# A change to a kernel

A Trainium2 kernel in raw Bass. Each change is traced through the code before it is run; then its result is given, and at the end why.

## The inputs

From the reference program:

~~~python
kernel_name = 'mk_flamingo_gated_d2_seqx_r4_995c9c'
~~~

The reference program's inputs, by name, type and shape:

~~~text
x: float32 [8, 256, 512]
ctx_2048: float32 [8, 256, 512]
g_xattn: float32 [2]
g_ffn: float32 [2]
L0_xattn_ssm_kernel: float32 [32, 512]
L0_xattn_D: float32 [32]
L0_ffn_w1: float32 [2048, 512]
L0_ffn_b1: float32 [2048]
L0_ffn_w2: float32 [512, 2048]
L0_ffn_b2: float32 [512]
L1_xattn_theta_w: float32 [128, 256]
L1_xattn_theta_b: float32 [128]
L1_xattn_phi_w: float32 [128, 256]
L1_xattn_phi_b: float32 [128]
L1_xattn_g_w: float32 [128, 256]
L1_xattn_g_b: float32 [128]
L1_xattn_ln_gamma: float32 [128, 512]
L1_xattn_ln_beta: float32 [128, 512]
L1_xattn_out_w: float32 [256, 128]
L1_xattn_out_b: float32 [256]
L1_ffn_w1: float32 [2048, 512]
L1_ffn_g1: float32 [512]
L1_ffn_w2: float32 [2048, 512]
L1_ffn_g2: float32 [512]
L1_ffn_w3: float32 [512, 2048]
L1_ffn_g3: float32 [2048]
~~~

## The kernel

This version passes the check below. Parts that the changes do not touch are left out, as marked.

~~~python
from contextlib import ExitStack, contextmanager
import concourse.bass as bass
from concourse import mybir
F32 = mybir.dt.float32
BF16 = mybir.dt.bfloat16
I16 = mybir.dt.int16
ALU = mybir.AluOpType
ACT = mybir.ActivationFunctionType
AX = mybir.AxisListType.X
RED = bass.bass_isa.ReduceOp
ds = bass.ds
P = 128
# ... lines 13 to 20 left out
    def done(self, ins):
        ins.then_inc(self.sem, 1)
        self.k += 1
    def wait(self):
        self.eng.wait_ge(self.sem, self.base + self.k)
    @contextmanager
    def loop(self, times, per):
        outer, before = self.base, self.k
# ... lines 29 to 33 left out
def flamingo_gated_block(nc, x_d, ctx_d, g_xattn_d, g_ffn_d, ssm_d, D_d, fw1_d, fb1_d, fw2_d, fb2_d,
                         theta_w_d, theta_b_d, phi_w_d, phi_b_d, g_w_d, g_b_d, gamma_d, beta_d,
                         out_w_d, out_b_d, bw1_d, bg1_d, bw2_d, bg2_d, bw3_d, bg3_d, out_d):
    NB, DM, L = x_d.shape
# ... lines 38 to 42 left out
    LB = L // P
    FT = FF // P
    G = 4
    NG = NT // G
# ... lines 47 to 56 left out
    with ExitStack() as ctx:
# ... lines 58 to 62 left out
        arena = sb("arena", [P, 176 * KB])
# ... lines 64 to 79 left out
        hid = cut(0, NG * FT * L).rearrange("p (q f n) -> p q f n", q=NG, f=FT)
        order2 = [(q + 2) % NG for q in range(NG)]
        xqT = cut(128, 4096, BF16).rearrange("p (k n) -> p k n", k=LB)
        fw1T = cut(144, 4096, BF16).rearrange("p (k f) -> p k f", k=LB)
        fw2T = cut(160, 4096, BF16).rearrange("p (f o) -> p f o", f=FT)
        hq = cut(128, 8192, BF16).rearrange("p (s f n) -> p s f n", s=2, f=FT)
# ... lines 86 to 116 left out
        prod, half = [[m.rearrange("p (r n) -> p r n", r=ROWS) for m in (turn[:, a:a + ROWS * 32], turn[:, a + 1024:a + 1024 + ROWS * 32])]
                      for a in (0, 2048)]
        w2i = turn[:, 2048:3072].bitcast(I16)
        w2b = turn[:, 3072:4096].bitcast(BF16)
        hqi2 = turn[:, 0:2048].bitcast(I16).rearrange("p (s n) -> p s n", s=2)
        tmp2 = turn[:, 2048:2048 + 2 * L].rearrange("p (s n) -> p s n", s=2)
        tmp3 = tmp2
        identf = sb("identf", [P, P])
        identb = sb("identb", [P, P], BF16)
        mean_w = sb("mean_w", [P, P])
        mhalf = sb("mhalf", [P, G])
        eps_ln = sb("eps_ln", [P, G])
        rms_w = sb("rms_w", [P, 4])
        gates = sb("gates", [P, 4])
        tg = sb("tg", [P, 4])
        b1n = cut(142, P)[0:FT, :]
        kpad = cut(132, KLEN)[0:HEADS, :]
        kern = cut(138, L)[0:HEADS, :]
        dcol = sb("dcol", [HEADS, 1])
        b1 = sb("b1", [P, FT])
        sw1 = sb("sw1", [P, FT])
        iw1 = sb("iw1", [P, FT])
        sw2 = sb("sw2", [P, LB])
        iw2 = sb("iw2", [P, LB])
        sw2b = sb("sw2b", [P, L])
        gated = sw2b[:, 0:P]
        diag = sw2b.rearrange("p (c n) -> p c n", c=LB)
        b2b = sb("b2b", [P, L])
        bn2 = sb("bn2", [P, 2, G, 6])
        mv2 = sb("mv2", [P, 2, G, 2])
        ve = sb("ve", [P, G])
        rstd2 = sb("rstd2", [P, 2, G])
        bn, mv, rstd = bn2[:, 0], mv2[:, 0], rstd2[:, 0]
        nmean = sb("nmean", [P, G])
        shift2 = sb("shift2", [P, 2, G])
        neg1 = sb("neg1", [P, G])
        warm = sb("warm", [P, 1])
        amax = sb("amax", [P, NT])
        am1 = sb("am1", [P, 2])
        amg = sb("amg", [P, 2])
        sx = sb("sx", [P, 2])
        isx = sb("isx", [P, 2])
        s1 = sb("s1", [P, FT])
        hmax = sb("hmax", [P, NT + G - 1])
        late = sb("late", [P, 2048])
        wT3 = late[:, 0:8 * P].rearrange("p (n k) -> p n k", n=8)
        gamma = late[:, 1024:1536]
        beta = late[:, 1536:2048]
        raw2 = [late[:, :], turn[:, 0:2048]]
        tint = late[:, :].bitcast(I16).rearrange("p (s n) -> p s n", s=4)
        wraw = [cut(112 + 4 * c, 2 * L) for c in range(4)]
        wint = cut(138, 1024).bitcast(I16).rearrange("p (s n) -> p s n", s=2)
        traw = [cut(160 + 4 * c, 2 * L) for c in range(4)]
        TC, WC = 3 * FF * L // (2 * P * L), FF * L // (2 * P * L)
        w3raw = turn[:, 3072:4096].rearrange("p (n k) -> p n k", n=8)
        cols3 = sb("cols3", [P, 4])
        gbb = sb("gbb", [P, LAT])
        asum = sb("asum", [P, 3, FT // 2])
        scol = sb("scol", [P, 3])
        smean = sb("smean", [P, 3])
        inv_s = sb("inv_s", [P, 3])
        ath = sb("ath", [P, 3])
        sm = sb("sm", [P, 12])
        nmx = sb("nmx", [P, 4])
        rsum = sb("rsum", [P, 4])
        rrec = sb("rrec", [P, 4])
        q4 = sb("q4", [P, 36])
        dn_scale = sb("dn_scale", [P, 4])
        up_scale = sb("up_scale", [P, 4, 2])
        ps = ctx.enter_context(nc.psum_tensor("ps", [P, 8, 512], F32))
        def bank_bf(b, n=1):
            return ps[:, b:b + n, :].rearrange("p b n -> p (b n)").bitcast(BF16)
        kpad_d = nc.dram_tensor("kpad_d", [HEADS, KLEN], F32, kind="Internal").ap()
        w1_d = nc.dram_tensor("w1_d", [FF * L], I16, kind="Internal").ap()
        tern_d = nc.dram_tensor("tern_d", [3, FF * L], I16, kind="Internal").ap()
        xq_d = nc.dram_tensor("xq_d", [2, P, 2 * L], BF16, kind="Internal").ap()
        hq_d = nc.dram_tensor("hq_d", [2, P, FF], BF16, kind="Internal").ap()
        x1_d = nc.dram_tensor("x1_d", [P, NT, L], F32, kind="Internal").ap()
        names = """consts_set small_in gate_in k_in d_added k_stored
        w2_scaled w2_used w2b_ready w2T_made w2T_out w1_max sw_ready iw_ready w1_used w1_in w1_ready b1_tr b1_out xn1_ready
# ... lines 197 to 203 stand in the diff
        stat_in stat_done nvar_ready rsx_ready ln_ready relu_done wt_done x3_done
        st4 r4_ready xc_ready xg_ready qs_ready qi_ready qb_ready xq_stored upa_done upb_done
        sil_done h_done sq_done r5_ready hg_done qs3_ready hqi3_ready hqb_ready hq_stored hT_tr hT_out dn_done fin_done
        stored dve_steps pool_steps tanh_done swd_ready swb_made swb_out""".split()
        S = {n: sem(n) for n in names}
        w2_in = [sem(f"w2_in{s}") for s in range(2)]
        traw_in = [sem(f"traw_in{s}") for s in range(4)]
        w1_raw = [sem(f"w1_raw{s}") for s in range(4)]
        w1_out = [sem(f"w1_out{s}") for s in range(2)]
        tint_out = [sem(f"tint_out{s}") for s in range(4)]
        toep_in = [sem(f"toep_in{s}") for s in range(2)]
        rows_in = [sem(f"rows_in{g}") for g in range(NG)]
        c_in = [sem(f"c_in{g}") for g in range(NG)]
        xT_in = [sem(f"xT_in{s}") for s in range(2)]
        hT_in = [sem(f"hT_in{s}") for s in range(2)]
        block = ctx.enter_context(nc.Block())
        def bcast_rows(ap, n):
            return bass.AP(ap.tensor, ap.offset, [[0, P], [1, n]])
        order1 = [t for half in range(TB) for t in range(half, NT, TB)]
        def sums_of(h):
            return range(2 * h - 4, 2 * h - 2) if 2 <= h < 14 else ()
        W1_LOAD, W1_REDUCE, W1_SCALE, W1_INVERT, W1_QUANT = 3, 5, 8, 9, 10
        def w1_at(step, h):
            n = h - step
            return (n // 2,) if n >= 0 and n % 2 == 0 and n // 2 < WC else ()
        def values_of(h):
            return range(12 * (h - 16) // 7, 12 * (h - 15) // 7) if 16 <= h < 30 else ()
        stream = [item for h in range(HEADS) for item in
                  [("sum", k) for k in sums_of(h)] + [("value", k) for k in values_of(h)] + [("w1", n) for n in w1_at(W1_QUANT, h)]]
        streamed = [item for item in stream if item[0] != "w1"]
        place = {item: m for m, item in enumerate(streamed)}
        FIRST_TURN = 20
        dve_adds = [NT - 4, NT - 2]
        act_copies = [n for n in range(NT // 2, NT) if n not in dve_adds]
        def x1_made(eng, n):
            if n in dve_adds:
                eng.wait_ge(S["x1_dve"], 2 + NT // 2 + dve_adds.index(n) + 1)
            else:
                eng.wait_ge(S["x1_out"], act_copies.index(n) + 1)
        def xn1_of(t):
            return xn1[t % 2][:, t // 2, :]
        def xn1_rows(t, n):
            a, b = xn1
            return bass.AP(a.tensor, a.offset + t // 2 * L, [list(a.ap[0]), [L, n // 2], [b.offset - a.offset, 2], [1, L]])
        def w1_chunk(n):
            return (fw1_d.rearrange("(n s p) k -> n p s k", s=2, p=P)[n],
                    w1_d.rearrange("(n s p k) -> n p s k", s=2, p=P, k=L)[n])
        def halves(m):
            return m.rearrange("p (s k) -> p s k", s=2)
        def xn0_made(eng, n):
            if n >= NT // 2:
                eng.wait_ge(S["xn0_act"], n - NT // 2 + 5)
            elif n % G < 2:
                eng.wait_ge(S["xn0_act"], n - 2 * (n // G) + 1)
            else:
                eng.wait_ge(S["xn0_dve"], n - 2 * (n // G) - 1)
        q_order = (0, 1, 2, 3, 6, 7, 4, 5)
        late_ctx = NT // 2
        def backwards(row):
            return bass.AP(row.tensor, row.offset + P - 1, [list(row.ap[0]), [P, LB], [-1, P]])
        def up_banks(t, c):
            if isinstance(t, int) and t < 2:
                return 3 + c % 2, 5 + c % 2
            return ((3, 5), (4, 6), (0, 1), (3, 5))[c]
        def w2T_place(c):
            return fw2T[:, :, c * P:(c + 1) * P], bank_bf(4 + 2 * (c % 2), 2).rearrange("p (f o) -> p f o", f=FT)
        @block.sync
        def _(sp):
            sp.dma_start(kern, ssm_d).then_inc(S["k_in"], 16)
            sp.dma_start(dcol[:, :], D_d.rearrange("(h o) -> h o", o=1)).then_inc(S["k_in"], 16)
            def tiles_of(g):
                t = order1[G * g]
                return slice(t, t + TB * (G - 1) + 1, TB)
            def load_x(g):
                sp.dma_start(x_res[:, tiles_of(g), :], x_rows[:, tiles_of(g), :]).then_inc(rows_in[g], 16)
            def load_ctx(g):
                sp.dma_start(ctx_nat[:, G * g:G * g + G, :], ctx_rows[:, tiles_of(g), :]).then_inc(c_in[g], 16)
            load_ctx(0)
            load_ctx(1)
            load_x(0)
# ... lines 284 to 358 left out
            for g in range(NG):
                sp.wait_ge(S["hqi_ready"], g + 1)
                if g == 0:
                    sp.wait_ge(S["hq_ready"], 1)
                sp.dma_start(x_res[:, G * g:G * g + G, :], x1_d[:, G * g:G * g + G, :]).then_inc(rows_in[g], 16)
            sp.wait_ge(S["hqi_ready"], 8)
            sp.dma_start(ctx3[:, :, :], ctx_rows).then_inc(c_in[0], 16)
            sp.wait_ge(S["hqi_ready"], 16)
# ... lines 367 to 372 left out
            sp.wait_ge(S["mm2_done"], NT)
# ... lines 374 to 416 left out
        def _(pool):
# ... lines 418 to 421 left out
            pool.memset(identb[:, :], 0.0).then_inc(S["consts_set"], 1)
# ... lines 423 to 429 left out
            for m in (identf, identb):
# ... lines 431 to 512 left out
            pool.wait_ge(S["hmax_ready"], 1)
            pool.partition_all_reduce(amg[:, 1:2], am1[:, 1:2], P, RED.max).then_inc(S["hmax_all"], 1)
# ... lines 515 to 588 left out
        def _(act):
            act.nop().then_inc(S["gelu_done"], 4)
# ... lines 591 to 727 left out
            def quant_x(g):
# ... lines 729 to 731 left out
                act.activation(wqi[:, g % 2, 0:tiles * L].rearrange("p (b s l) -> p b s l", b=tiles // 2, s=2), xn1_rows(G * g, tiles),
                               ACT.Copy, scale=isx[:, 0:1]).then_inc(S["xqi_ready"], 1)
            def gelu(r, q, tiles):
                for f in tiles:
                    act.wait_ge(S["mm1_done"], FT * r + f + 1)
                    act.activation(hid[:, q, f, :], ps[:, f % 4, :],
                                   ACT.Gelu, bias=b1[:, f:f + 1], scale=s1[:, f:f + 1]).then_inc(S["gelu_done"], 1)
# ... lines 739 to 744 left out
            first, second = range(FT // 2), range(FT // 2, FT)
            gelu(0, 2, first)
# ... lines 747 to 771 left out
            def quant_h(r, n):
                act.wait_ge(S["sx2_ready"], 1)
                for c in range(4):
                    k = 4 * r + c
                    if k >= 2:
                        act.wait_ge(S["hq_ready"], k - 1)
                    tiles = 4 if k else 2
                    act.activation(hqi2[:, c % 2, 0:tiles * L],
                                   hid[:, r, 4 * c:4 * c + tiles, :].rearrange("p f n -> p (f n)"),
                                   ACT.Copy, scale=isx[:, 1:2]).then_inc(S["hqi_ready"], 1)
            quant_h(0, 0)
            for r in range(NG):
                if r + 1 < NG:
                    quant_h(r + 1, 0)
                for j in range(G):
                    k = G * r + j
                    act.wait_ge(S["mm2_done"], k + 1)
                    if k >= 2:
                        act.wait_ge(S["x2_done"], 4 + k - 1)
                    act.activation(tmp2[:, k % 2, :], ps[:, 2 * j, :], ACT.Copy).then_inc(S["a_out"], 1)
# ... lines 792 to 874 left out
            def h_squares(t, s, n):
                first, end = ((0, 3), (3, 4))[n]
                act.wait_ge(S["h_done"], 4 * t + end + 2)
                sl = slice(first * L, end * L)
# ... lines 879 to 922 left out
        def _(pe):
            pe.nop().then_inc(S["y_ready"], 2)
            pe.wait_ge(S["consts_set"], 10)
            def weight_T(up, src, dst):
                for n in range(16):
                    kk, j = n // 4, n % 4
                    at = j * L + kk * P if up else n * P
                    last = pe.transpose(dst[:, n * P:(n + 1) * P], src[:, at:at + P], identb[:, :])
# ... lines 931 to 990 left out
            for u in range(4):
                if u % 2 == 0:
                    pe.wait_ge(toep_in[u // 2], 16 * (HEADS // 8) + 16)
                else:
                    pe.wait_ge(S["q_out_act"], G + NT // 2)
                head(HEADS // 2 + u, u % 2, None)
            pe.wait_ge(S["o_done"], 2 + HEADS // 2)
            for h in range(FIRST_TURN, FIRST_TURN + NT // 2):
                u, b = h % 4, h - FIRST_TURN
                if u % 2 == 0:
                    pe.wait_ge(toep_in[u // 2], 16 * (h // 4) + 16)
                if b >= 2:
                    pe.wait_ge(S["x1_dve"], b + 1)
                head(h, h % 2, [qT[:, l * NB + b, 0:P] for l in range(LB)])
            for u in range(4):
                if u % 2 == 0:
                    pe.wait_ge(toep_in[u // 2], 16 * (HEADS // 4 - 1) + 16)
                if u < 2:
                    pe.wait_ge(S["x1_dve"], NT // 2 + u + 1)
                head(HEADS - 4 + u, u % 2, None)
            pe.wait_ge(S["prod_done"], HEADS + 1)
            for n in act_copies:
                if n == act_copies[G]:
                    pe.wait_ge(S["prod_done"], HEADS + 2)
                    pe.wait_ge(S["small_in"], 32)
                    pe.transpose(ps[:, 4, 0:FT], b1n, identf[0:FT, 0:FT]).then_inc(S["b1_tr"], 1)
                pe.matmul(ps[:, n % 8, :], identf[:, :], x_res[:, order1[n], :], start=True, stop=False)
            pe.wait_ge(S["gated_made"], 1)
            for n in range(NT // 2, NT):
                b = order1[n] // 2
                added = n in act_copies
                if n == NT // 2:
                    pe.wait_ge(S["b1_out"], 1)
                    pe.wait_ge(S["o_done"], HEADS + 2)
                for l in range(LB):
                    src = qT[:, l * NB + b, P:2 * P]
                    last = pe.matmul(ps[:, n % 8, l * P:(l + 1) * P], src, gated, start=not added, stop=not added or l == LB - 1)
                last.then_inc(S["back_tr"], 1)
            pe.wait_ge(S["x1_out"], len(act_copies))
            pe.wait_ge(S["x1_dve"], 2 + NT // 2 + len(dve_adds))
            def rows_T(g):
                pe.wait_ge(S["xqb_ready"], g + 1)
                if g >= 2:
                    pe.wait_ge(S["xq_out"], g - 1)
                dst = bank_bf(4 + 2 * (g % 2), 2)
                for n in range(16):
                    last = pe.transpose(dst[:, n * P:(n + 1) * P], wqb[:, g % 2, n * P:(n + 1) * P], identb[:, :])
                last.then_inc(S["xq_tr"], 1)
            def mm1(r, tiles):
                pe.wait_ge(S["xq_out"], r + 1)
                for f in tiles:
                    pe.wait_ge(S["gelu_done"], FT * r + f + 1)
                    for k in range(LB):
                        last = pe.matmul(ps[:, f % 4, :], fw1T[:, k, f * P:(f + 1) * P], xqT[:, k, ds(L * r, L)],
                                         start=(k == 0), stop=(k == LB - 1))
                    last.then_inc(S["mm1_done"], 1)
            rows_T(0)
            pe.wait_ge(S["w1_ready"], 4)
            mm1(0, range(G))
            rows_T(1)
            mm1(0, range(G, FT))
            mm1(1, range(FT // 2))
            rows_T(2)
            rows_T(3)
            mm1(1, range(FT // 2, FT))
            def w2_T(c, s):
                pe.wait_ge(S["w2b_ready"], c + 1)
                pe.wait_ge(S["w2T_out"], c + 1)
                weight_T(False, w2b, bank_bf(4 + 2 * s, 2)).then_inc(S["w2T_made"], 1)
            pe.wait_ge(S["xq_out"], NG)
            with pe.Fori(0, 2) as r:
                mm1(r + 2, range(4))
                w2_T(2 * r, 0)
                mm1(r + 2, range(4, 12))
                w2_T(2 * r + 1, 1)
                mm1(r + 2, range(12, FT))
            pe.wait_ge(S["gelu_done"], NG * FT + 4)
            pe.wait_ge(S["swd_ready"], 1)
            for c in range(LB):
                last = pe.matmul(ps[:, 1, c * P:(c + 1) * P], mean_w[:, :], diag[:, c, :], start=True, stop=True)
# ... lines 1071 to 1085 stand in the diff
                if c == 0:
                    pe.wait_ge(S["late_in"], 11 * 16)
                    for n in range(8):
                        last = pe.transpose(ps[:, 5 + 2 * (n // 4), (n % 4) * P:(n % 4 + 1) * P], w3raw[:, n, :], identf[:, :])
                    last.then_inc(S["w3_tr"], 1)
            for r in range(1, NG):
                pe.wait_ge(S["hq_ready"], 4 * r + 4)
                for j in range(G):
                    pe.wait_ge(S["x2_done"], G * r + j + 1)
                    for f in range(FT):
                        last = mm2(r, j, f)
                    last.then_inc(S["mm2_done"], 1)
            pe.wait_ge(S["x2_done"], NT + 1)
            pe.wait_ge(c_in[0], 32)
            def project(b, p):
                pe.wait_ge(S["x3_done"], 2 * b + 2)
                for d in range(2):
                    last = pe.matmul(ps[:, 0, :], wT3[:, d, :], ctx3[:, ds(2 * b + d, 1), :].rearrange("p a t -> p (a t)"),
                                     start=(d == 0), stop=(d == 1))
                last.then_inc(S["pj_ready"], 1)
                pe.wait_ge(S["xn3_ready"], b + 1)
                for d in range(2):
                    last = pe.matmul(ps[:, 1, :], wT3[:, 2 + d, :], xnb[:, p, d, :], start=(d == 0), stop=(d == 1))
                last.then_inc(S["pj_ready"], 1)
                if isinstance(b, int) and b == 0:
                    pe.wait_ge(S["x2_done"], NT + 2)
                else:
                    pe.wait_ge(S["gx_out"], b)
                if not (isinstance(b, int) and b <= 1):
                    pe.wait_ge(S["nvar_ready"], b - 1)
                for k in range(4):
                    for d in range(2):
                        last = pe.matmul(ps[:, 2, k * P:(k + 1) * P], xnb[:, p, d, k * P:(k + 1) * P], wT3[:, 4 + d, :],
                                         start=(d == 0), stop=(d == 1))
                last.then_inc(S["pj_ready"], 1)
            def scores(b, p):
                pe.wait_ge(S["th_out"], b + 1)
                for k in range(4):
                    if isinstance(b, int) and b == 0 and k % 2:
                        pe.wait_ge(S["x2_done"], NT + 3 + k // 2)
                    pe.matmul(ps[:, 3 + k, :], thT[:, p, k * P:(k + 1) * P], phx[:, p, :],
                              start=True, stop=True).then_inc(S["sc_ready"], 1)
            def prob_T(p, tb, k):
                return pe.transpose(ps[:, 3 + k, tb * P:(tb + 1) * P], prob[:, p, tb, k * P:(k + 1) * P], identf[:, :])
            def attn_body(b, p, nxt, prev):
                if nxt:
                    project(b + 1, 1 - p)
                    if prev:
                        out_proj(b - 1, b + 2)
                if nxt:
                    pe.wait_ge(S["pn_ready"], 4 * b + 4)
                    for k in range(4):
                        for tb in range(4):
                            last = prob_T(p, tb, k)
                        last.then_inc(S["pt_tr"], 1)
                else:
                    pe.wait_ge(S["exp_done"], 4 * b + 4)
                    for tb in range(4):
                        pe.wait_ge(S["pn_ready"], 4 * b + tb + 1)
                        for k in range(4):
                            last = prob_T(p, tb, k)
                            if tb == 3:
                                last.then_inc(S["pt_tr"], 1)
                if not nxt:
                    pe.wait_ge(S["ln_ready"], b)
                pe.wait_ge(S["gx_out"], b + 1)
                for k in range(4):
                    pe.wait_ge(S["pt_out"], 4 * b + k + 1)
                    last = pe.matmul(ps[:, 7, :], gx[:, p, k, :], probT[:, k, :], start=(k == 0), stop=(k == 3))
                last.then_inc(S["tx_done"], 1)
                if not nxt:
                    out_proj(b - 1, NB)
                if nxt:
                    scores(b + 1, 1 - p)
                if nxt:
                    pe.wait_ge(S["gx_out"], b + 2)
                    latent_mean(b)
            def latent_mean(b):
                pe.wait_ge(S["stat_in"], b + 1)
                pe.matmul(ps[:, 2, 0:2], mean_w[:, :], sm[:, 0:2], start=True, stop=True).then_inc(S["stat_done"], 1)
# ... lines 1166 to 1194 left out
            def hidden_T(t, n, parts, bank):
                per = FT // parts
                for f in range(per):
                    last = pe.transpose(bank_bf(bank)[:, f * P:(f + 1) * P], hqb[:, (per * n + f) * P:(per * n + f + 1) * P],
                                        identb[:, :])
                last.then_inc(S["hT_tr"], 1)
            def down(t, s, first, end):
                if first == 0:
                    pe.wait_ge(S["fin_done"], t + 1)
                for f in range(first, end):
# ... lines 1205 to 1243 left out
        def _(v):
# ... lines 1245 to 1249 left out
            v.nop().then_inc(S["x2_done"], 4)
# ... lines 1251 to 1367 left out
                dv.done(v.tensor_reduce(amax[:, n:n + 1], xn1_of(order1[n]), AX, ALU.max, apply_absolute_value=True))
            v.wait_ge(S["tanh_done"], 1)
            for h in range(HEADS // 2 - 1, HEADS):
                head(h, h % 2)
                w1_work(h)
                if h > FIRST_TURN and h <= FIRST_TURN + NT // 2:
                    back_stats(h - FIRST_TURN - 1)
                if FIRST_TURN <= h < FIRST_TURN + NT // 2:
                    back_add(h - FIRST_TURN)
                if HEADS - 4 <= h < HEADS - 1:
                    w1_widen(h - HEADS + 4)
            x = half[(HEADS - 1) % 2]
            v.wait_ge(S["prod_done"], HEADS + 2)
            dv.done(v.tensor_tensor(x[:, :, 0:16], x[:, :, 0:16], x[:, :, 16:32], ALU.add))
            dv.wait()
            v.tensor_tensor(qT[:, :, HD * (HEADS - 1):HD * HEADS], x[:, :, 0:8], x[:, :, 8:16], ALU.add).then_inc(S["o_done"], 1)
            v.wait_ge(S["b1_tr"], 1)
            v.tensor_copy(b1[:, :], ps[:, 4, 0:FT]).then_inc(S["b1_out"], 1)
            w1_widen(3)
            for n in range(NT // 2):
                largest(n)
            def x1_add(n):
                t = order1[n]
                v.wait_ge(S["back_tr"], n + 1 - NT // 2)
                v.tensor_tensor(x_res[:, t, :], ps[:, n % 8, :], x_res[:, t, :], ALU.add).then_inc(S["x1_dve"], 1)
            for g in range(2, NG):
                for n in dve_adds if g == NG - 1 else ():
                    x1_add(n)
                stats([x_res[:, order1[G * g + j], :] for j in range(G)], g, S["st1"], S["rs1"],
                      lambda j: x1_made(v, G * g + j))
            for n in range(NT // 2, NT):
                largest(n)
            dv.wait()
            v.tensor_reduce(am1[:, 0:1], amax[:, :], AX, ALU.max).then_inc(S["amax_ready"], 1)
            def tensor_scale(j, all_ready):
                v.wait_ge(all_ready, 1)
                dv.done(v.tensor_scalar(sx[:, j:j + 1], amg[:, j:j + 1], 1.0 / QMAX, QUANT_EPS, ALU.mult, ALU.max))
                dv.wait()
                return v.reciprocal(isx[:, j:j + 1], sx[:, j:j + 1])
            tensor_scale(0, S["amax_all"]).then_inc(S["sx_ready"], 1)
            v.wait_ge(S["sx_ready"], 1)
            dv.done(v.tensor_scalar(wqi[:, 0, 2 * L:4 * L].rearrange("p (b s l) -> p b s l", b=1, s=2), xn1_rows(2, 2), isx[:, 0:1], None,
                                    ALU.mult))
            dv.wait()
            v.tensor_copy(wqb[:, 0, 2 * L:4 * L], wqi[:, 0, 2 * L:4 * L])
            v.wait_ge(S["xqi_ready"], 1)
            v.tensor_copy(wqb[:, 0, 0:2 * L], wqi[:, 0, 0:2 * L]).then_inc(S["xqb_ready"], 1)
            v.tensor_scalar(s1[:, :], sw1[:, :], sx[:, 0:1], None, ALU.mult).then_inc(S["s1_ready"], 1)
            def rows_out(g):
                v.wait_ge(S["xq_tr"], g + 1)
                v.tensor_copy(xqT[:, :, g * L:(g + 1) * L].rearrange("p k (t n) -> p t k n", t=G),
                              bank_bf(4 + 2 * (g % 2), 2).rearrange("p (t k n) -> p t k n", t=G, k=LB)).then_inc(S["xq_out"], 1)
            def rows_widen(g):
                v.wait_ge(S["xqi_ready"], g + 1)
                if g >= 2:
                    v.wait_ge(S["xq_tr"], g - 1)
                v.tensor_copy(wqb[:, g % 2, :], wqi[:, g % 2, :]).then_inc(S["xqb_ready"], 1)
            hid_all = hid.rearrange("p q f n -> p (q f n)")
            def hid_max(n, first):
                v.wait_ge(S["gelu_done"], 4 * n + 4 + 4)
                dv.done(v.tensor_reduce(hmax[:, ds(n, 1)], hid_all[:, ds(first, 4 * L)], AX, ALU.max,
                                        apply_absolute_value=True))
            rows_out(0)
            rows_widen(1)
            rows_out(1)
            for n in range(4):
                hid_max(n, 4 * L * n + 2 * FT * L)
                if n == 2:
                    rows_widen(2)
            rows_widen(3)
            dv.done(v.tensor_scalar(ath[:, :], smean[:, :], -1.0, 1.0, ALU.mult, ALU.add))
            dv.wait()
            dv.done(v.reciprocal(ath[:, :], ath[:, :]))
            dv.done(v.tensor_scalar(smean[:, :], smean[:, :], 1.0, None, ALU.add))
            dv.wait()
            v.tensor_tensor(ath[:, :], ath[:, :], smean[:, :], ALU.mult).then_inc(S["btot_ready"], 1)
            def w2_scales(c):
                v.wait_ge(w2_in[c % 2], 16 * (c // 2) + 16)
                scales(sw2[:, c:c + 1], iw2[:, c:c + 1], raw2[c % 2], "w2_scaled")
            def w2_out(c):
# ... lines 1448 to 1459 stand in the diff
                    w2_out(n // 2)
                    w2_scales(n // 2 + 2)
                if n == 3:
                    dv.wait()
                    v.wait_ge(S["w2_scaled"], LB)
                    for c in range(LB):
                        last = v.tensor_scalar(diag[:, c, :], identf[:, :], sw2[:, c:c + 1], None, ALU.mult)
                    last.then_inc(S["swd_ready"], 1)
                if n == 4:
                    w2_out(2)
            for f in range(G):
                v.wait_ge(S["gelu_done"], NG * FT - G + f + 1 + 4)
                dv.done(v.tensor_reduce(hmax[:, NT - 1 + f:NT + f], hid[:, 1, FT - G + f, :], AX, ALU.max,
                                        apply_absolute_value=True))
            dv.wait()
# ... lines 1475 to 1484 stand in the diff
            v.tensor_scalar(sw2b[:, :], sw2b[:, :], sx[:, 1:2], tg[:, 2:3], ALU.mult, ALU.mult)
            def widen_h(q):
                for c in range(0 if q else 1, 4):
                    v.wait_ge(S["hqi_ready"], 4 * q + c + 1)
                    if q >= 2:
                        v.wait_ge(S["mm2_done"], G * (q - 1))
                    v.tensor_copy(hq[:, q % 2, 4 * c:4 * c + 4, :].rearrange("p f n -> p (f n)"),
                                  hqi2[:, c % 2, :]).then_inc(S["hq_ready"], 1)
            def to_residual(k):
                t = G * order2[k // G] + k % G
                if k % G == 0:
                    v.wait_ge(rows_in[order2[k // G]], 32)
                v.tensor_tensor(x_res[:, t, :], tmp2[:, k % 2, :], x_res[:, t, :], ALU.add).then_inc(S["x2_done"], 1)
            def attn_stats(b):
                for d in range(2):
                    last = v.bn_stats(bn[:, d, :], x_res[:, ds(2 * b + d, 1), :].rearrange("p a l -> p (a l)"))
                dv.done(last)
                dv.wait()
                settle()
                for d in range(2):
                    v.bn_aggr(mv[:, d, :], bn[:, d, :]).then_inc(S["st3"], 1)
            def attn_x(b, p):
                v.wait_ge(S["rs3"], b + 1)
                for d in range(2):
                    last = v.tensor_scalar(xnb[:, p, d, :], x_res[:, ds(2 * b + d, 1), :].rearrange("p a l -> p (a l)"),
                                           mv[:, d, 0:1], rstd[:, d:d + 1], ALU.subtract, ALU.mult)
                last.then_inc(S["xn3_ready"], 1)
            widen_h(0)
            w3 = ps[:, 5:8:2, :]
            v.wait_ge(S["w3_tr"], 1)
            v.tensor_scalar(wT3[:, 6:8, :].rearrange("p a b -> p (a b)"), w3[:, 1, 2 * P:], tg[:, 1:2], None, ALU.mult)
            v.tensor_copy(wT3[:, 0:4, :].rearrange("p a b -> p (a b)"), w3[:, 0, :])
            v.tensor_copy(wT3[:, 4:6, :].rearrange("p a b -> p (a b)"), w3[:, 1, 0:2 * P]).then_inc(S["w3_out"], 1)
            for q in range(NG):
                if q + 1 < NG:
                    widen_h(q + 1)
                for j in range(G):
                    k = G * q + j
                    v.wait_ge(S["a_out"], k + 1)
                    dv.done(v.tensor_tensor(tmp2[:, k % 2, :], ps[:, 2 * j + 1, :], tmp2[:, k % 2, :], ALU.add))
                    if j >= 1:
                        to_residual(k - 1)
                    dv.wait()
                    dv.done(v.tensor_tensor(tmp2[:, k % 2, :], tmp2[:, k % 2, :], sw2b[:, :], ALU.mult))
                    dv.wait()
                    if k == NT - 4:
                        attn_x(0, 0)
                    if k == NT - 3:
                        attn_stats(1)
                    if k == NT - 2:
                        attn_x(1, 1)
                to_residual(G * q + G - 1)
                if order2[q] == 0:
                    v.wait_ge(S["x2_done"], 4 + G * q + G)
                    attn_stats(0)
            v.wait_ge(S["ath_ready"], 1)
            dv.done(v.tensor_scalar(ath[:, :], ath[:, :], 0.5 / QMAX, None, ALU.mult))
            dv.wait()
            dv.done(v.tensor_scalar(ath[:, 2:3], ath[:, 2:3], tg[:, 3:4], None, ALU.mult))
            v.wait_ge(S["late_in"], 11 * 16)
            v.wait_ge(c_in[0], 32)
            dv.done(v.tensor_scalar(cols3[:, 2:4], cols3[:, 2:4], tg[:, 1:2], None, ALU.mult))
            dv.wait()
            v.wait_ge(S["x2_done"], NT + 4)
            def gx_copy(b, p):
                v.wait_ge(S["pj_ready"], 3 * b + 3)
                v.tensor_tensor(gx[:, p, :, :], ps[:, 2, :].rearrange("p (b l) -> p b l", b=4),
                                gbb[:, :].unsqueeze(1).to_broadcast([P, 4, LAT]), ALU.add).then_inc(S["gx_out"], 1)
            def row_max(b):
                for k in range(4):
                    v.wait_ge(S["sc_ready"], 4 * b + k + 1)
                    v.tensor_reduce(nmx[:, k:k + 1], ps[:, 3 + k, :], AX, ALU.max, negate=True).then_inc(S["mx_ready"], 1)
            def normalise(b, p):
                for k in range(4):
                    v.wait_ge(S["exp_done"], 4 * b + k + 1)
                    dv.done(v.reciprocal(rrec[:, k:k + 1], rsum[:, k:k + 1]))
                    dv.wait()
                    v.tensor_scalar(prob[:, p, k, :], prob[:, p, k, :], rrec[:, k:k + 1], None,
                                    ALU.mult).then_inc(S["pn_ready"], 1)
            def latent_stats(b):
# ... lines 1565 to 1790 left out
~~~

## The check

Each version is built for the chip and then run in the instruction-level simulator with its race detector on. The run must end, and the outputs must be finite and agree with the reference within bounds. A version can fail by a data race, a semaphore race, a deadlock, NaN or inf, wrong values, a read of memory that it has not written, or a refusal by the build. The simulator fills memory that was never written with NaN and refuses most reads of bytes that still belong to an earlier tile.

## Change 1, to the kernel above

~~~diff
--- before.py
+++ after.py
@@ -197,7 +197,7 @@
         c_tr c_out q_tr q_out_dve q_out_act st0 rs0 xn0_act xn0_dve
         kv_ready y_ready cd_ready qd_ready prod_done o_done tern_used
         gated_made back_tr x1_out x1_dve b2_ready xb_added st1 rs1 x1_saved amax_ready amax_all sx_ready s1_ready xqi_ready xqb_ready xq_tr xq_out
-        mm1_done gelu_done hmax_ready hmax_all sx2_ready hqi_ready hq_ready mm2_done a_out x2_done
+        mm1_done gelu_done hmax_ready hmax_all sx2_ready hqi_ready h_first hq_ready mm2_done a_out x2_done
         bsum_ready bsum_all binv_ready bw_in bw_ready btot_ready ath_ready
         w3_tr w3_out late_in gs_in
         st3 rs3 xn3_ready pj_ready th_out gx_out sc_ready mx_ready exp_done pn_ready pt_tr pt_out tx_done
@@ -1071,15 +1071,22 @@
             last.then_inc(S["swb_made"], 1)
             pe.wait_ge(S["w2T_out"], LB + 2)
             def mm2(r, j, f):
+                first = 2 if r == 0 and f < 8 else f // 8 * 8
                 return pe.matmul(ps[:, 2 * j + f // 8, :], hq[:, r % 2, f, j * P:(j + 1) * P], fw2T[:, f, :],
-                                 start=(f % 8 == 0), stop=(f % 8 == 7))
+                                 start=(f == first), stop=(f % 8 == 7))
+            for n in range(10):
+                pe.matmul(ps[:, 7, :], identb[:, :], xqT[:, 0, 0:L], start=True, stop=True)
+            for f in (2, 3):
+                pe.wait_ge(S["h_first"], f - 1)
+                for j in range(G):
+                    mm2(0, j, f)
             for c in range(4):
                 pe.wait_ge(S["hq_ready"], c + 1)
                 if c == 2:
                     pe.wait_ge(S["swb_out"], 1)
                     pe.wait_ge(S["w3_out"], 1)
                 for j in range(G):
-                    for f in range(4 * c, 4 * c + 4):
+                    for f in range(4 * c, 4 * c + 4 if c else 2):
                         last = mm2(0, j, f)
                     if c == 3:
                         last.then_inc(S["mm2_done"], 1)
@@ -1448,12 +1455,12 @@
                 v.wait_ge(S["w2T_made"], c + 1)
                 v.tensor_copy(*w2T_place(c)).then_inc(S["w2T_out"], 1)
             w2_scales(0)
+            rows_out(2)
+            rows_out(3)
             for n in range(4):
                 hid_max(n + 4, 4 * L * n + 3 * FT * L)
                 if n == 1:
-                    rows_out(2)
-                    rows_out(3)
-            w2_scales(1)
+                    w2_scales(1)
             for n in range(7):
                 hid_max(n + 8, 4 * L * n)
                 if n in (0, 2):
@@ -1475,10 +1482,10 @@
             v.tensor_reduce(am1[:, 1:2], hmax[:, :], AX, ALU.max).then_inc(S["hmax_ready"], 1)
             tensor_scale(1, S["hmax_all"]).then_inc(S["sx2_ready"], 1)
             v.wait_ge(S["sx2_ready"], 1)
-            dv.done(v.tensor_scalar(hqi2[:, 0, 2 * L:4 * L], hid[:, 0, 2:4, :].rearrange("p f n -> p (f n)"), isx[:, 1:2], None,
-                                    ALU.mult))
-            dv.wait()
-            v.tensor_copy(hq[:, 0, 2:4, :].rearrange("p f n -> p (f n)"), hqi2[:, 0, 2 * L:4 * L])
+            for f in (2, 3):
+                dv.done(v.tensor_scalar(hqi2[:, 0, f * L:f * L + L], hid[:, 0, f, :], isx[:, 1:2], None, ALU.mult))
+                dv.wait()
+                v.tensor_copy(hq[:, 0, f, :], hqi2[:, 0, f * L:f * L + L]).then_inc(S["h_first"], 1)
             v.wait_ge(S["hqi_ready"], 1)
             v.tensor_copy(hq[:, 0, 0:2, :].rearrange("p f n -> p (f n)"), hqi2[:, 0, 0:2 * L]).then_inc(S["hq_ready"], 1)
             v.wait_ge(S["swb_out"], 1)
~~~

### Trace

**Step 1. The diff, hunk by hunk.**
- Names: a semaphore `h_first` is added.
- Tensor queue: `mm2` takes a new `start` rule (f = 2 for r = 0, f < 8). Ten matmuls are added from `identb` and `xqT[:, 0, 0:L]` into bank 7. Early products for f = 2, 3 go into banks 0, 2, 4, 6 behind `h_first`. The c = 0 loop shrinks to f = 0, 1.
- Vector queue: `rows_out(2)` and `rows_out(3)` move ahead of the `hid_max(n + 4, ...)` loop, and `w2_scales(1)` moves inside it at n == 1. Touched: banks 4 to 7, `xqT`, `xq_out`, `raw2[1]`.
- Vector queue: the quantise and widen of f = 2, 3 is split into two one-tile trips, each incrementing `h_first`. Touched: `hqi2[:, 0, ...]`, `hq[:, 0, 2..3]`.

**Step 2. `h_first`.** It comes from the `names` list through `S = {n: sem(n) ...}`. It has one incrementing engine, by 1 per trip, so its values are 1 and 2. The tensor queue waits `f - 1`, which is 1 for f = 2 and 2 for f = 3. Each wait has a single meaning, and nothing in the printed lines clears it.

**Step 3. The accumulation order.** For r = 0 and f < 8, `first` is 2. The issue order per bank 2j is f = 2, 3, then 0, 1 (c = 0), then 4 to 7 (c = 1), with stop at 7. The start at f = 2 clears the bits of bank 2j, and the rest add. For c = 2, f = 8 gives first = 8 in bank 2j+1. For r >= 1, `first` is 0 or 8 as before. Each f appears once: 2, 3 early, then 0, 1, and 4 to 15. The sums are complete, and no other group opens in banks 0, 2, 4, 6 in between.

**Step 4. Bank 7 under the warming matmuls.** Could some engine still be reading bank 7? `w2T_place(c)` reads banks 6 and 7 for odd c, and `pe.wait_ge(S["w2T_out"], LB + 2)` stands before the new lines, so those copies are over. The next user of bank 7 is the transposes `ps[:, 5 + 2 * (n // 4), ...]` on the same engine, which overwrite; the Trainium skill's PSUM page states that PSUM writes land in issue order on TensorE. The reader of those transposes waits `w3_tr`. The f >= 8 group of j = 3 starts in bank 7 after `w3_out`. The output side is clean.

**Step 5. Where the moving operand of the warming matmuls lies.** `xqT = cut(128, 4096, BF16)` is viewed as `(k n)` with k = 4. `rows_out` writes columns up to g = 3, so n = 4·512 = 2048, that is 8192 bf16 elements or 16 KiB. The count of `cut` is therefore in 4-byte words, and `xqT` covers 128 to 144 KiB of the arena.

`hq = cut(128, 8192, BF16)` starts at the same 128 KiB, with s = 2, f = 16, n = 512: 32 KiB, 16 KiB per slot. So `hq` slot 0 is exactly the bytes of `xqT`. One f tile is 512·2 = 1 KiB. The operand `xqT[:, 0, 0:L]` is the first 1 KiB, which is `hq[:, 0, 0, :]`.

**Step 6. Who writes that 1 KiB, and what orders it?** The vector engine writes it in `v.tensor_copy(hq[:, 0, 0:2, :]..., hqi2[:, 0, 0:2 * L]).then_inc(S["hq_ready"], 1)` behind `v.wait_ge(S["hqi_ready"], 1)`. `hqi_ready` is raised by `quant_h(0, 0)`, which waits `sx2_ready`. That comes from the vector engine after `hmax_all`, and so from `hmax_ready` and the last `gelu_done` values. In the earlier code, the `mm1` reads of `xqT` were covered by that chain, since each gelu waits `mm1_done`.

The ten new matmuls come after `pe.wait_ge(S["gelu_done"], NG * FT + 4)`, after the `swd_ready` products and after the `w2T_out` wait, so no `mm1_done` covers them. They carry no `then_inc`.

**Step 7. Could a later signal of the tensor queue cover them before the copy?** After `last.then_inc(S["swb_made"], 1)`, the queue runs the ten matmuls, then waits `h_first`, issues `mm2(0, j, f)` with no increment, and waits `hq_ready` >= 1, which the conflicting copy itself raises. The first increment after the warming is `last.then_inc(S["w3_tr"], 1)`, behind that wait. So no semaphore raised after the warming matmuls can have been seen by the copy.

The lines left out of the scalar and Pool queues cannot close it either: whatever they wait for, the tensor engine publishes nothing between `swb_made` and `hq_ready`. `swb_made` is an earlier instruction, so its completion does not mean the later matmuls have read. The copy's `swb_out` wait also stands after it.

In the other direction, nothing makes the warming wait for or precede the copy. The read and the write of arena bytes 128 to 129 KiB are unordered on two engines.

**Step 8. The f = 2, 3 writes.** These land at 130 to 132 KiB, beside the warming operand and not on it. The early products read them behind `h_first`. The `mm1` readers of those bytes are covered by `gelu_done`. This place is sound.

**Step 9. Moved `rows_out`.** `rows_out(2)` waits `xq_tr` 3 and `rows_out(3)` waits 4. `rows_T(2)` needs `xqb_ready` 3, given by `rows_widen(2)` earlier on the vector queue. It follows `mm1(1, range(8))`, whose last wait is `gelu_done` 16+7+1 = 24, fed by the scalar engine from `mm1_done`. `rows_T(3)` needs `xqb_ready` 4 and `xq_out` 2, both already issued. The columns written, 2L to 4L, are first read by `mm1(2)` behind `xq_out` >= 4. No cycle appears.

**Step 10. Moved `w2_scales(1)`.** It still precedes `w2_out(0)`, and order among the `w2_scaled` increments is 0, 1, 2, 3 as before. The body of `scales` is left out. Its loads are awaited by `w2_in[1]`.

**Step 11. `hqi2` reuse.** The split writes 1 KiB tiles at f·L for f = 2, 3, disjoint from the scalar engine's 0 to 2L at c = 0. The scalar engine's refill at k = 2 waits `hq_ready` 1, raised by a later instruction of the strict FIFO that holds both readers. Each copy follows `dv.wait()`.

**Step 12. Weighing.** The accumulation, the new semaphore and the moves hold. The warming matmuls read bytes that are also `hq[:, 0, 0, :]`, with no increment between them and the vector engine's overwrite. The values go to a discarded bank, so the numbers would stay right, and no hang follows. The forecast is that the race detector reports the unordered tensor read and vector write of the shared arena bytes. A pass would need the detector to overlook a pair that happens to be apart in time.

Verdict before the run: it fails with a data race (chance of passing: 10 in 100).

### Result

The version failed with a data race.

~~~text
RaceCondition: Single-core race (core 0)
WRITE(arena) without proper synchronization with prior op READ(arena) which is PE instruction #918, but this WRITE is only synchronized with PE instructions through #908.
Prior Instruction I-3566 :  PE Matmult out=[dt.float32@ps_set+3584:[[4096, 128], [1, 512]]] in=[dt.bfloat16@arena_set+65536:[[90112, 128], [1, 512]], dt.bfloat16@identb_set:[[128, 128], [1, 128]]] start_tensor_calc=True stop_tensor_calc=True tile_size=(128, 128) tile_position=(0, 0) 
Current Instruction I-5234 : DVE TensorCopy wait:S[hqi_ready]>=1 out=[dt.bfloat16@arena_set+65536:[[90112, 128], [1, 1024]]] in=[dt.int16@turn_set:[[8192, 128], [1, 1024]]]  update:S[hq_ready]++1
~~~

## Trying a fix

Steps 5 to 7 found it. PE #918 writes `ps` +3584, bank 7, and reads `arena` +65536 (128 KiB), which DVE I-5234 overwrites while synchronized only through PE #908. `fw2T` supplies a finished operand that outlives the warming, without another semaphore.

~~~diff
--- before.py
+++ after.py
@@ -1076,5 +1076,5 @@
                                  start=(f == first), stop=(f % 8 == 7))
             for n in range(10):
-                pe.matmul(ps[:, 7, :], identb[:, :], xqT[:, 0, 0:L], start=True, stop=True)
+                pe.matmul(ps[:, 7, :], identb[:, :], fw2T[:, 0, :], start=True, stop=True)
             for f in (2, 3):
                 pe.wait_ge(S["h_first"], f - 1)
~~~

The `w2T_out` wait at LB + 2 already protects the `mm2` reads of `fw2T`, so it protects the warming reads too. `fw2T[:, 0, :]` has the same 512 bf16 columns and lies at 160 KiB, outside both slots of `hq`. Later reuse must already follow `mm2_done`, raised after the warming. No count or space changes. The remaining risk is a second race behind the moved `w2_scales(1)`, whose `scales` body is left out. Chance of passing: 91 in 100.

The patched version passed the check.

The pass confirms that the reported race is gone and that no second fault shows in the simulator; the patched version was not run on a chip. The patch cures the fault: the operand no longer shares bytes with `hq`, no wait is added, and no part of the change is given up. The later writers of the bytes of `fw2T` stand in left-out lines; but the kernel before the change passed, so they are already ordered after the `mm2` reads of `fw2T[:, 0, :]`, which come after the warming on the same queue. No run tested the moved `w2_scales(1)` alone.

## Why change 1 failed

A read on one engine and an overwrite on another need an order through semaphores, direct or by way of other engines, whatever names the bytes carry. The Trainium skill's page "Trainium Architecture — The Big Picture" calls unsynchronised concurrent access to the same memory a real hazard, and the message reports such a pair. Before the change, `gelu_done` covered the last reads of these bytes.

On a chip the outputs should survive (not run). The transposes fill all 512 columns of bank 7 before the `w3_tr` reader, and TensorE's PSUM writes land in issue order, so the raced values are discarded.

The trace in hindsight. The cause is the one reported; steps 5 to 7 decided it, and they hold.

Steps 9 and 10 rested partly on left-out scalar lines and on the unprinted body of `scales`. The patched version keeps the moved `rows_out` and `w2_scales(1)`, the split quantise and the new `start` rule, which settles those doubts for the simulator only.

To carry over. When dummy matmuls are added to keep TensorE busy, check which other names share the operand's arena bytes, and whether any increment after those reads reaches the next writer before it overwrites them; a discarded result does not excuse the read.
